# A change to a kernel

A Trainium2 kernel in raw Bass. Each change is traced through the code before it is run; then its result is given, and at the end why.

## The inputs

From the reference program:

~~~python
kernel_name = 'mk_adj_preln_d1_adj_r2_e95156'
_drawn_inputs = setup_inputs
def setup_inputs(seed: int=0):
    np.random.seed(seed)
    _w = jnp.asarray
    def _rec_inputs():
        import jax
        import jax.numpy as jnp
        _gk = jax.random.key(seed)
        x = -0.0005207 + 1.001 * jax.random.normal(jax.random.fold_in(_gk, 1), (4096, 128), jnp.float32)
        _w = (1.0 + jnp.arange(4096, dtype=jnp.float32)) ** (-0.5)
        _w = _w / _w.mean()
        _pij = jnp.clip(0.000488281 * _w[:, None] * _w[None, :], 0.0, 1.0)
        _a = jax.random.uniform(jax.random.fold_in(_gk, 2), (4096, 4096)) < _pij
        _a = jnp.logical_or(_a, jnp.eye(4096, dtype=bool))
        _af = _a.astype(jnp.float32)
        _af = _af * jax.random.uniform(jax.random.fold_in(_gk, 3), (4096, 4096), jnp.float32, 0.05, 1)
        adj = _af
        return (x, adj)
    x, adj = _rec_inputs()
    def _L0_gnn_setup():
        import jax, jax.numpy as jnp
        import numpy as np
        N = 4096
        D = 128
        L = 3
        def _cxin_conv(x, a, eps, W, b):
            ax = a @ x
            h = ax + (1.0 + eps[0]) * ax
            for i in range(L):
                h = jax.nn.relu(h @ W[i].T + b[i])
            return h
        key = jax.random.key(seed)
        ks = jax.random.split(key, 8)
        s = 1.0 / np.sqrt(D)
        return {'x1': jax.random.normal(ks[0], (N, D), jnp.float32), 'x2': jax.random.normal(ks[1], (N, D), jnp.float32), 'G1': jax.random.uniform(ks[2], (N, N), jnp.float32), 'G2': jax.random.uniform(ks[3], (N, N), jnp.float32), 'eps1': jnp.zeros((1,), jnp.float32), 'eps2': jnp.zeros((1,), jnp.float32), 'W1': jax.random.normal(ks[4], (L, D, D), jnp.float32) * s, 'b1': jnp.zeros((L, D), jnp.float32), 'W2': jax.random.normal(ks[5], (L, D, D), jnp.float32) * s, 'b2': jnp.zeros((L, D), jnp.float32), 'Wm': jax.random.normal(ks[6], (D, 2 * D), jnp.float32) * (1.0 / np.sqrt(2 * D)), 'bm': jnp.zeros((D,), jnp.float32)}
    _L0_gnn_all = _L0_gnn_setup()
    _L0_gnn_in = {k: v for k, v in _L0_gnn_all.items() if k in ('x2', 'eps1', 'eps2', 'W1', 'b1', 'W2', 'b2', 'Wm', 'bm')}
    del _L0_gnn_all
    return {'x': x, 'adj': adj, 'L0_gnn_x2': _L0_gnn_in['x2'], 'L0_gnn_eps1': _L0_gnn_in['eps1'], 'L0_gnn_eps2': _L0_gnn_in['eps2'], 'L0_gnn_W1': _L0_gnn_in['W1'], 'L0_gnn_b1': _L0_gnn_in['b1'], 'L0_gnn_W2': _L0_gnn_in['W2'], 'L0_gnn_b2': _L0_gnn_in['b2'], 'L0_gnn_Wm': _L0_gnn_in['Wm'], 'L0_gnn_bm': _L0_gnn_in['bm']}
def setup_inputs(seed=0):
    import zlib
    import numpy as np
    out = dict(_drawn_inputs(seed))
    spreads = {'L0_gnn_b1': (0.0, 0.1), 'L0_gnn_b2': (0.0, 0.1), 'L0_gnn_bm': (0.0, 0.1)}
    factors = {}
    for name, (base, spread) in spreads.items():
        noise = np.random.default_rng([zlib.crc32(name.encode()), seed]).standard_normal(out[name].shape)
        drawn = base * np.exp(spread * noise) if base else spread * noise
        out[name] = jnp.asarray(drawn.astype(out[name].dtype))
    for name, factor in factors.items():
        out[name] = (out[name] * factor).astype(out[name].dtype)
    return out
~~~

## The kernel

This version passes the check below.

~~~python
from contextlib import ExitStack
import concourse.bass as bass
from concourse import mybir
def gnn_layer_kernel(nc, adj_tiles, x_tiles, x2_tiles, x_t, w_t, bias_t, eps, out_t):
    F32 = mybir.dt.float32
    F32R = mybir.dt.float32r
    ALU = mybir.AluOpType
    ACT = mybir.ActivationFunctionType
    UNITS_ALL, P, UNIT_COLS = adj_tiles.shape
    D = x_t.shape[0]
    N = x_t.shape[1]
    CW = 512
    JB = UNIT_COLS // CW
    CHUNKS = N // CW
    U = UNITS_ALL // CHUNKS
    BLOCKS = N // P
    RING = 4
    LAYERS = 3
    STEPS = LAYERS + 1
    MATS = 2 * LAYERS + 2
    LN_EPS = 1e-5
    BRANCH_ORDER = (1, 0)
    FIRST_BRANCH = BRANCH_ORDER[0]
    assert U % RING == 0 and U == 8
    FINE_LOADS = 3
    FINE_SIGNALS = JB - 1
    X_SLOTS = 4
    WARM_UP = 12
    LAYER_AFTER = {1: 0, 3: 1, 5: 2}
    MERGE_AFTER = 6
    OPERAND_AFTER = {1: 0, 3: 1, 5: 2, 7: 3}
    LAST = CHUNKS - 1
    LAST_LAYER_AFTER = {0: 0, 1: 1, 2: 2}
    LAST_MERGE_AFTER = 3
    LAST_OPERAND_AFTER = {1: 0, 3: 1, 4: 2, 5: 3}
    SPLIT_FROM = 4
    ACT_QUARTERS, DVE_QUARTERS = (0, 2), (1, 3)
    QUARTERS = 4
    QUARTER = CW // QUARTERS
    with ExitStack() as ctx:
        def sb(name, shape, dt=F32):
            return ctx.enter_context(nc.sbuf_tensor(name, shape, dt))
        def bank(name):
            return ctx.enter_context(nc.psum_tensor(name, [P, CW], F32))
        def sem(name):
            return ctx.enter_context(nc.semaphore(name))
        adj_raw = sb("adj_raw", [P, RING, UNIT_COLS])
        adj_hi = sb("adj_hi", [P, RING, UNIT_COLS], F32R)
        adj_lo = sb("adj_lo", [P, RING, UNIT_COLS], F32R)
        feat_hi = sb("feat_hi", [P, 2, BLOCKS, D], F32R)
        feat_lo = sb("feat_lo", [P, 2, BLOCKS, D], F32R)
        x_rows = sb("x_rows", [P, X_SLOTS, JB, D])
        x2_rows = sb("x2_rows", [P, X_SLOTS, JB, D])
        stats = sb("stats", [P, JB, 6])
        mean_var = sb("mean_var", [P, JB, 2])
        var_eps = sb("var_eps", [P, JB])
        std = sb("std", [P, JB])
        rstd0 = sb("rstd0", [P, JB])
        newton = sb("newton", [P, JB])
        rstd = sb("rstd", [P, JB])
        shift = sb("shift", [P, JB])
        w_raw = sb("w_raw", [P, MATS, D])
        w_hi = sb("w_hi", [P, MATS, D], F32R)
        w_lo = sb("w_lo", [P, MATS, D], F32R)
        bias = sb("bias", [P, MATS - 1])
        eps_sb = sb("eps_sb", [P, 2])
        ax_scale = sb("ax_scale", [P, 2])
        root_of_zero = sb("root_of_zero", [P, 1])
        zeros = sb("zeros", [P, CW], mybir.dt.bfloat16)
        act_f = sb("act_f", [P, 2, CW])
        act_hi = sb("act_hi", [P, 2, CW], F32R)
        act_lo = sb("act_lo", [P, 2, CW], F32R)
        x_res = sb("x_res", [P, CW])
        y_sb = sb("y_sb", [P, CW])
        acc = [bank(f"acc{b}") for b in range(2)]
        hidden = [bank(f"hidden{b}") for b in range(2)]
        merged = bank("merged")
        hidden_quarter = [hidden[0], bank("hidden_quarter1"), hidden[1], bank("hidden_quarter3")]
        merged_pair = [merged, bank("merged_pair")]
        raw_loaded = [sem(f"raw_loaded{s}") for s in range(RING)]
        fine_loaded = [sem(f"fine_loaded{s}") for s in range(FINE_LOADS * FINE_SIGNALS)]
        x_loaded = [sem(f"x_loaded{s}") for s in range(X_SLOTS)]
        x2_loaded = [sem(f"x2_loaded{s}") for s in range(X_SLOTS)]
        w_loaded = sem("w_loaded")
        bias_loaded = sem("bias_loaded")
        eps_loaded = sem("eps_loaded")
        res_loaded = sem("res_loaded")
        out_stored = sem("out_stored")
        hi_made = sem("hi_made")
        lo_made = sem("lo_made")
        fine_hi_made = sem("fine_hi_made")
        fine_lo_made = sem("fine_lo_made")
        zeros_made = sem("zeros_made")
        unit_used = sem("unit_used")
        stats_step = sem("stats_step")
        var_made = sem("var_made")
        std_made = sem("std_made")
        rstd_made = sem("rstd_made")
        feat1_hi_made = sem("feat1_hi_made")
        relu_made = sem("relu_made")
        feat2_hi_made = sem("feat2_hi_made")
        feat1_lo_made = sem("feat1_lo_made")
        feat2_lo_made = sem("feat2_lo_made")
        w_hi_made = sem("w_hi_made")
        w_lo_made = sem("w_lo_made")
        scale_made = sem("scale_made")
        first_acc_done = sem("first_acc_done")
        hidden_done = [sem(f"hidden_done{b}") for b in range(2)]
        act_hi_made = [sem(f"act_hi_made{b}") for b in range(2)]
        act_f_made = [sem(f"act_f_made{b}") for b in range(2)]
        act_lo_made = [sem(f"act_lo_made{b}") for b in range(2)]
        merged_done = sem("merged_done")
        y_made = sem("y_made")
        quarter_f_made = [sem(f"quarter_f_made{q}") for q in range(QUARTERS)]
        quarter_done = [sem(f"quarter_done{q}") for q in range(QUARTERS)]
        pair_y_made = [sem(f"pair_y_made{p}") for p in range(2)]
        pair_stored = [sem(f"pair_stored{p}") for p in range(2)]
        def f32(ap):
            return ap.bitcast(F32)
        def quarter(q):
            return slice(q * QUARTER, (q + 1) * QUARTER)
        def pair(p):
            return slice(2 * p * QUARTER, 2 * (p + 1) * QUARTER)
        first, late = BRANCH_ORDER
        block = ctx.enter_context(nc.Block())
        @block.sync
        def _(sp):
            def load_unit(c, u):
                if not (isinstance(c, int) and c * U + u < RING):
                    sp.wait_ge(lo_made, c * U + (u + 1 - RING))
                sp.dma_start(adj_raw[:, u % RING, :], adj_tiles[c * U + u]).then_inc(raw_loaded[u % RING], 16)
            def load_x(u):
                if u >= X_SLOTS:
                    sp.wait_ge(feat1_lo_made, u + 1 - X_SLOTS)
                sp.dma_start(x_rows[:, u % X_SLOTS], x_tiles[u]).then_inc(x_loaded[u % X_SLOTS], 16)
            for u in range(U):
                load_x(u)
                if u >= X_SLOTS:
                    sp.wait_ge(feat2_lo_made, u + 1 - X_SLOTS)
                sp.dma_start(x2_rows[:, u % X_SLOTS], x2_tiles[u]).then_inc(x2_loaded[u % X_SLOTS], 16)
                if u < FINE_LOADS:
                    for j in range(JB):
                        cols = slice(j * CW, (j + 1) * CW)
                        done = fine_loaded[u * FINE_SIGNALS + j] if j < FINE_SIGNALS else raw_loaded[u]
                        sp.dma_start(adj_raw[:, u, cols], adj_tiles[u][:, cols]).then_inc(done, 16)
                else:
                    load_unit(0, u)
                if u == U - 2:
                    sp.dma_start(w_raw[:, :, :], w_t).then_inc(w_loaded, 16)
                    sp.dma_start(bias[:, :], bias_t).then_inc(bias_loaded, 16)
                    sp.dma_start(eps_sb[:, :], eps.partition_broadcast(P)).then_inc(eps_loaded, 16)
            with sp.Fori(1, CHUNKS) as c:
                for u in range(U):
                    load_unit(c, u)
            sp.wait_ge(pair_y_made[0], 1)
            sp.dma_start(out_t[:, N - CW:N - 2 * QUARTER], y_sb[:, pair(0)]).then_inc(pair_stored[0], 16)
            sp.wait_ge(pair_stored[0], 16)
            sp.wait_ge(pair_stored[1], 16)
        @block.gpsimd
        def _(pool):
            for u in range(U):
                rows = slice(u * JB, (u + 1) * JB)
                pool.wait_ge(x2_loaded[u % X_SLOTS], 16 * (u // X_SLOTS + 1))
                pool.wait_ge(feat2_hi_made, u + 1)
                nc.gpsimd.tensor_tensor(feat_lo[:, 1, rows, :], x2_rows[:, u % X_SLOTS], f32(feat_hi[:, 1, rows, :]),
                                        ALU.subtract).then_inc(feat2_lo_made, 1)
                pool.wait_ge(feat1_hi_made, u + 1)
                pool.wait_ge(relu_made, u + 1)
                nc.gpsimd.tensor_tensor(feat_lo[:, 0, rows, :], x_rows[:, u % X_SLOTS], f32(feat_hi[:, 0, rows, :]),
                                        ALU.subtract).then_inc(feat1_lo_made, 1)
            pool.wait_ge(w_loaded, 16)
            nc.gpsimd.tensor_copy(w_hi[:, :, :], w_raw[:, :, :]).then_inc(w_hi_made, 1)
            pool.wait_ge(w_hi_made, 1)
            nc.gpsimd.tensor_tensor(w_lo[:, :, :], w_raw[:, :, :], f32(w_hi[:, :, :]),
                                    ALU.subtract).then_inc(w_lo_made, 1)
            pool.dma_start(x_res[:, :], x_t[:, 0:CW]).then_inc(res_loaded, 16)
            with pool.Fori(0, CHUNKS - 1) as c:
                pool.wait_ge(y_made, c + 1)
                pool.dma_start(out_t[:, bass.ds(c * CW, CW)], y_sb[:, :]).then_inc(out_stored, 16)
                pool.wait_ge(out_stored, 16 * (c + 1))
                pool.dma_start(x_res[:, :], x_t[:, bass.ds(c * CW + CW, CW)]).then_inc(res_loaded, 16)
            pool.wait_ge(out_stored, 16 * (CHUNKS - 1))
        @block.scalar
        def _(act):
            def high_of_unit(c, u):
                act.wait_ge(raw_loaded[u % RING], 16 * (c * (U // RING) + (u // RING + 1)))
                if not (isinstance(c, int) and c * U + u < RING):
                    act.wait_ge(unit_used, c * U + (u + 1 - RING))
                nc.scalar.activation(adj_hi[:, u % RING, :], adj_raw[:, u % RING, :], ACT.Copy).then_inc(hi_made, 1)
            def source(m, k, b):
                if k > 0:
                    act.wait_ge(hidden_done[b], m * LAYERS + k)
                    return hidden[b], dict(func=ACT.Relu, bias=bias[:, b * LAYERS + k - 1:b * LAYERS + k])
                if b == FIRST_BRANCH:
                    act.wait_ge(first_acc_done, m + 1)
                else:
                    act.wait_ge(unit_used, m * U + U)
                return acc[b], dict(func=ACT.Identity, scale=ax_scale[:, b:b + 1])
            def branch_operand(m, k, b):
                src, how = source(m, k, b)
                nc.scalar.activation(act_hi[:, b, :], src[:, :], **how).then_inc(act_hi_made[b], 1)
                nc.scalar.activation(act_f[:, b, :], src[:, :], **how).then_inc(act_f_made[b], 1)
            def operand(m, k):
                for b in BRANCH_ORDER:
                    branch_operand(m, k, b)
            def fine_high(u, j):
                slot, cols = u % RING, slice(j * CW, (j + 1) * CW)
                last = j == FINE_SIGNALS
                if u < FINE_LOADS and not last:
                    act.wait_ge(fine_loaded[u * FINE_SIGNALS + j], 16)
                else:
                    act.wait_ge(raw_loaded[slot], 16 * (u // RING + 1))
                if u >= RING:
                    act.wait_ge(unit_used, u + 1 - RING)
                nc.scalar.activation(adj_hi[:, slot, cols], adj_raw[:, slot, cols], ACT.Copy).then_inc(
                    hi_made if last else fine_hi_made, 1)
            def high_of_x2(u):
                act.wait_ge(x2_loaded[u % X_SLOTS], 16 * (u // X_SLOTS + 1))
                nc.scalar.activation(feat_hi[:, 1, u * JB:(u + 1) * JB, :], x2_rows[:, u % X_SLOTS],
                                     ACT.Copy).then_inc(feat2_hi_made, 1)
            def std_of_x(u):
                act.wait_ge(var_made, u + 1)
                nc.scalar.activation(std[:, :], var_eps[:, :], ACT.Sqrt).then_inc(std_made, 1)
            def rectify(u):
                act.wait_ge(rstd_made, u + 1)
                for j in range(JB):
                    xs = x_rows[:, u % X_SLOTS, j, :]
                    last = nc.scalar.activation(xs, xs, ACT.Relu, bias=shift[:, j:j + 1], scale=rstd[:, j:j + 1])
                last.then_inc(relu_made, 1)
                act.wait_ge(relu_made, u + 1)
                nc.scalar.activation(feat_hi[:, 0, u * JB:(u + 1) * JB, :], x_rows[:, u % X_SLOTS],
                                     ACT.Copy).then_inc(feat1_hi_made, 1)
            act.wait_ge(zeros_made, 1)
            nc.scalar.activation(root_of_zero[:, :], zeros[:, 0:1], ACT.Sqrt)
            for u in range(U):
                high_of_x2(u)
                std_of_x(u)
                for j in range(JB):
                    fine_high(u, j)
                rectify(u)
            act.wait_ge(bias_loaded, 16)
            act.wait_ge(scale_made, 1)
            with act.Fori(1, LAST) as c:
                for u in range(U):
                    high_of_unit(c, u)
                    if u in OPERAND_AFTER:
                        operand(c - 1, OPERAND_AFTER[u])
            for u in range(U):
                high_of_unit(LAST, u)
                if u in LAST_OPERAND_AFTER:
                    operand(LAST - 1, LAST_OPERAND_AFTER[u])
            for k in range(STEPS):
                branch_operand(LAST, k, first)
            act.wait_ge(unit_used, CHUNKS * U)
            for q in range(QUARTERS):
                nc.scalar.activation(act_f[:, late, quarter(q)], acc[late][:, quarter(q)], ACT.Identity,
                                     scale=ax_scale[:, late:late + 1]).then_inc(quarter_f_made[q], 1)
            for l in range(LAYERS):
                for q in ACT_QUARTERS:
                    act.wait_ge(quarter_done[q], l + 1)
                    nc.scalar.activation(act_f[:, late, quarter(q)], hidden_quarter[q][:, 0:QUARTER], ACT.Relu,
                                         bias=bias[:, late * LAYERS + l:late * LAYERS + l + 1]).then_inc(
                                             quarter_f_made[q], 1)
            act.wait_ge(pair_y_made[1], 1)
            act.dma_start(out_t[:, N - 2 * QUARTER:N], y_sb[:, pair(1)]).then_inc(pair_stored[1], 16)
            act.wait_ge(pair_stored[1], 16)
        @block.vector
        def _(dve):
            chain = [0]
            def step(ins):
                chain[0] += 1
                ins.then_inc(stats_step, 1)
                dve.wait_ge(stats_step, chain[0])
            def low_of_unit(c, u):
                dve.wait_ge(raw_loaded[u % RING], 16 * (c * (U // RING) + (u // RING + 1)))
                dve.wait_ge(hi_made, c * U + (u + 1))
                if not (isinstance(c, int) and c * U + u < RING):
                    dve.wait_ge(unit_used, c * U + (u + 1 - RING))
                nc.vector.tensor_tensor(adj_lo[:, u % RING, :], adj_raw[:, u % RING, :], f32(adj_hi[:, u % RING, :]),
                                        ALU.subtract).then_inc(lo_made, 1)
            def low_of_branch(m, k, b):
                dve.wait_ge(act_hi_made[b], m * STEPS + (k + 1))
                dve.wait_ge(act_f_made[b], m * STEPS + (k + 1))
                nc.vector.tensor_tensor(act_lo[:, b, :], act_f[:, b, :], f32(act_hi[:, b, :]),
                                        ALU.subtract).then_inc(act_lo_made[b], 1)
            def low_of_operand(m, k):
                for b in BRANCH_ORDER:
                    low_of_branch(m, k, b)
            def result(m):
                dve.wait_ge(merged_done, m + 1)
                dve.wait_ge(res_loaded, 16 * (m + 1))
                nc.vector.scalar_tensor_tensor(y_sb[:, :], merged[:, :], bias[:, MATS - 2:MATS - 1], x_res[:, :],
                                               ALU.add, ALU.add).then_inc(y_made, 1)
            def variances(u):
                dve.wait_ge(x_loaded[u % X_SLOTS], 16 * (u // X_SLOTS + 1))
                for j in range(JB):
                    last = nc.vector.bn_stats(stats[:, j, :], x_rows[:, u % X_SLOTS, j, :])
                step(last)
                for j in range(JB):
                    last = nc.vector.bn_aggr(mean_var[:, j, :], stats[:, j, :])
                step(last)
                nc.vector.tensor_scalar(var_eps[:, :], mean_var[:, :, 1], LN_EPS, None, ALU.add).then_inc(var_made, 1)
            def scale_and_shift(u):
                r0, nt = rstd0[:, :], newton[:, :]
                dve.wait_ge(std_made, u + 1)
                step(nc.vector.reciprocal(r0, std[:, :]))
                step(nc.vector.tensor_tensor(nt, r0, r0, ALU.mult))
                step(nc.vector.scalar_tensor_tensor(nt, nt, -0.5, var_eps[:, :], ALU.mult, ALU.mult))
                step(nc.vector.scalar_tensor_tensor(rstd[:, :], nt, 1.5, r0, ALU.add, ALU.mult))
                nc.vector.scalar_tensor_tensor(shift[:, :], mean_var[:, :, 0], -1.0, rstd[:, :],
                                               ALU.mult, ALU.mult).then_inc(rstd_made, 1)
            def fine_low(u, j):
                slot, cols = u % RING, slice(j * CW, (j + 1) * CW)
                last = j == FINE_SIGNALS
                if u < FINE_LOADS and not last:
                    dve.wait_ge(fine_loaded[u * FINE_SIGNALS + j], 16)
                else:
                    dve.wait_ge(raw_loaded[slot], 16 * (u // RING + 1))
                if last:
                    dve.wait_ge(hi_made, u + 1)
                else:
                    dve.wait_ge(fine_hi_made, u * FINE_SIGNALS + j + 1)
                if u >= RING:
                    dve.wait_ge(unit_used, u + 1 - RING)
                nc.vector.tensor_tensor(adj_lo[:, slot, cols], adj_raw[:, slot, cols], f32(adj_hi[:, slot, cols]),
                                        ALU.subtract).then_inc(lo_made if last else fine_lo_made, 1)
            nc.vector.memset(zeros[:, :], 0.0).then_inc(zeros_made, 1)
            for u in range(U):
                variances(u)
                scale_and_shift(u)
                for j in range(JB):
                    fine_low(u, j)
            dve.wait_ge(eps_loaded, 16)
            dve.wait_ge(bias_loaded, 16)
            nc.vector.tensor_scalar(ax_scale[:, :], eps_sb[:, :], 1.0, 1.0, ALU.add, ALU.add).then_inc(scale_made, 1)
            with dve.Fori(1, LAST) as c:
                for u in range(U):
                    low_of_unit(c, u)
                    if u in OPERAND_AFTER:
                        low_of_operand(c - 1, OPERAND_AFTER[u])
                result(c - 1)
            for u in range(U):
                low_of_unit(LAST, u)
                if u in LAST_OPERAND_AFTER:
                    low_of_operand(LAST - 1, LAST_OPERAND_AFTER[u])
            result(LAST - 1)
            for k in range(STEPS):
                low_of_branch(LAST, k, first)
            for l in range(LAYERS):
                for q in DVE_QUARTERS:
                    dve.wait_ge(quarter_done[q], l + 1)
                    nc.vector.tensor_scalar(act_f[:, late, quarter(q)], hidden_quarter[q][:, 0:QUARTER],
                                            bias[:, late * LAYERS + l:late * LAYERS + l + 1], 0.0,
                                            ALU.add, ALU.max).then_inc(quarter_f_made[q], 1)
            dve.wait_ge(res_loaded, 16 * CHUNKS)
            for p in range(2):
                for q in (2 * p, 2 * p + 1):
                    dve.wait_ge(quarter_done[q], LAYERS + 1)
                nc.vector.scalar_tensor_tensor(y_sb[:, pair(p)], merged_pair[p][:, 0:2 * QUARTER],
                                               bias[:, MATS - 2:MATS - 1], x_res[:, pair(p)],
                                               ALU.add, ALU.add).then_inc(pair_y_made[p], 1)
        @block.tensor
        def _(pe):
            def product(out, lhs_hi, lhs_lo, rhs_hi, rhs_lo, start, stop, lo_ready):
                nc.tensor.matmul(out, lhs_lo, rhs_hi, start=start, stop=False)
                nc.tensor.matmul(out, lhs_hi, rhs_hi, start=False, stop=False)
                if lo_ready is not None:
                    pe.wait_ge(*lo_ready)
                return nc.tensor.matmul(out, lhs_hi, rhs_lo, start=False, stop=stop)
            def columns(u, j):
                return u % RING, slice(j * CW, (j + 1) * CW)
            def first_aggregate(u, b):
                fine = b == FIRST_BRANCH
                pe.wait_ge(feat2_hi_made if b else feat1_hi_made, u + 1)
                if not fine:
                    pe.wait_ge(hi_made, u + 1)
                for j in range(JB):
                    if fine and j < FINE_SIGNALS:
                        pe.wait_ge(fine_hi_made, u * FINE_SIGNALS + j + 1)
                    elif fine:
                        pe.wait_ge(hi_made, u + 1)
                    s, cols = columns(u, j)
                    nc.tensor.matmul(acc[b][:, :], feat_hi[:, b, u * JB + j, :], adj_hi[:, s, cols],
                                     start=(u == 0 and j == 0), stop=False)
                pe.wait_ge(feat2_lo_made if b else feat1_lo_made, u + 1)
                for j in range(JB):
                    s, cols = columns(u, j)
                    nc.tensor.matmul(acc[b][:, :], feat_lo[:, b, u * JB + j, :], adj_hi[:, s, cols],
                                     start=False, stop=False)
                if not fine:
                    pe.wait_ge(lo_made, u + 1)
                for j in range(JB):
                    if fine and j < FINE_SIGNALS:
                        pe.wait_ge(fine_lo_made, u * FINE_SIGNALS + j + 1)
                    elif fine:
                        pe.wait_ge(lo_made, u + 1)
                    s, cols = columns(u, j)
                    last = nc.tensor.matmul(acc[b][:, :], feat_hi[:, b, u * JB + j, :], adj_lo[:, s, cols],
                                            start=False, stop=(u == U - 1 and j == JB - 1))
                signal(u, b, last)
            def aggregate(c, u, b):
                if u == 0:
                    pe.wait_ge(act_f_made[b], (c - 1) * STEPS + 1)
                pe.wait_ge(hi_made, c * U + (u + 1))
                for j in range(JB):
                    s, cols = columns(u, j)
                    last = product(acc[b][:, :], feat_hi[:, b, u * JB + j, :], feat_lo[:, b, u * JB + j, :],
                                   adj_hi[:, s, cols], adj_lo[:, s, cols],
                                   start=(u == 0 and j == 0), stop=(u == U - 1 and j == JB - 1),
                                   lo_ready=(lo_made, c * U + (u + 1)) if j == 0 else None)
                signal(u, b, last)
            def signal(u, b, last):
                if b != FIRST_BRANCH:
                    last.then_inc(unit_used, 1)
                elif u == U - 1:
                    last.then_inc(first_acc_done, 1)
            def branch_layer(m, l, b):
                w = b * LAYERS + l
                pe.wait_ge(act_hi_made[b], m * STEPS + (l + 1))
                pe.wait_ge(act_f_made[b], m * STEPS + (l + 1))
                product(hidden[b][:, :], w_hi[:, w, :], w_lo[:, w, :], act_hi[:, b, :], act_lo[:, b, :],
                        start=True, stop=True,
                        lo_ready=(act_lo_made[b], m * STEPS + (l + 1))).then_inc(hidden_done[b], 1)
            def layer(m, l):
                if l == 0:
                    pe.wait_ge(w_hi_made, 1)
                    pe.wait_ge(w_lo_made, 1)
                for b in BRANCH_ORDER:
                    branch_layer(m, l, b)
            def merge(m):
                for b in BRANCH_ORDER:
                    w = 2 * LAYERS + b
                    pe.wait_ge(act_hi_made[b], m * STEPS + STEPS)
                    last = product(merged[:, :], w_hi[:, w, :], w_lo[:, w, :], act_hi[:, b, :], act_lo[:, b, :],
                                   start=(b == BRANCH_ORDER[0]), stop=(b == BRANCH_ORDER[1]), lo_ready=(act_lo_made[b], m * STEPS + STEPS))
                last.then_inc(merged_done, 1)
            def last_merge_of_first():
                w, ready = 2 * LAYERS + first, LAST * STEPS + STEPS
                pe.wait_ge(act_hi_made[first], ready)
                for p in range(2):
                    product(merged_pair[p][:, 0:2 * QUARTER], w_hi[:, w, :], w_lo[:, w, :], act_hi[:, first, pair(p)],
                            act_lo[:, first, pair(p)], start=True, stop=False,
                            lo_ready=(act_lo_made[first], ready) if p == 0 else None)
            def quarter_layer(l, q):
                pe.wait_ge(quarter_f_made[q], l + 1)
                nc.tensor.matmul(hidden_quarter[q][:, 0:QUARTER], w_raw[:, late * LAYERS + l, :],
                                 act_f[:, late, quarter(q)], start=True, stop=True).then_inc(quarter_done[q], 1)
            def quarter_merge(q):
                pe.wait_ge(quarter_f_made[q], LAYERS + 1)
                at = (q % 2) * QUARTER
                nc.tensor.matmul(merged_pair[q // 2][:, at:at + QUARTER], w_raw[:, 2 * LAYERS + late, :],
                                 act_f[:, late, quarter(q)], start=False, stop=(q % 2 == 1)).then_inc(quarter_done[q], 1)
            pe.wait_ge(zeros_made, 1)
            for _ in range(WARM_UP):
                nc.tensor.matmul(merged[:, :], zeros[:, 0:P], zeros[:, :], start=True, stop=True)
            for u in range(U):
                for b in BRANCH_ORDER:
                    first_aggregate(u, b)
            with pe.Fori(1, LAST) as c:
                for u in range(U):
                    for b in BRANCH_ORDER:
                        aggregate(c, u, b)
                    if u in LAYER_AFTER:
                        layer(c - 1, LAYER_AFTER[u])
                    if u == MERGE_AFTER:
                        merge(c - 1)
            for u in range(SPLIT_FROM):
                for b in BRANCH_ORDER:
                    aggregate(LAST, u, b)
                if u in LAST_LAYER_AFTER:
                    layer(LAST - 1, LAST_LAYER_AFTER[u])
                if u == LAST_MERGE_AFTER:
                    merge(LAST - 1)
            for u in range(SPLIT_FROM, U):
                aggregate(LAST, u, first)
            for u in range(SPLIT_FROM, U):
                aggregate(LAST, u, late)
                if u < U - 1:
                    branch_layer(LAST, u - SPLIT_FROM, first)
            last_merge_of_first()
            for l in range(LAYERS):
                for q in range(QUARTERS):
                    quarter_layer(l, q)
            for q in range(QUARTERS):
                quarter_merge(q)
def kernel(x, adj, L0_gnn_x2, L0_gnn_eps1, L0_gnn_eps2, L0_gnn_W1, L0_gnn_b1, L0_gnn_W2, L0_gnn_b2, L0_gnn_Wm,
           L0_gnn_bm):
    import numpy as np
    import concourse.bacc as bacc
    from concourse import mybir
    from concourse.bass_utils import run_bass_kernel_spmd
    P, CW, JB = 128, 512, 4
    x, adj, x2 = np.asarray(x), np.asarray(adj), np.asarray(L0_gnn_x2)
    n, d = x.shape
    units = n // (P * JB)
    def rows(a):
        return np.ascontiguousarray(a.reshape(units, JB, P, d).transpose(0, 2, 1, 3))
    adj_tiles = adj.reshape(n // CW, CW, units, JB, P).transpose(0, 2, 4, 3, 1)
    ins = {
        "adj_tiles": adj_tiles.reshape(n // CW * units, P, JB * CW),
        "x_tiles": rows(x),
        "x2_tiles": rows(x2),
        "x_t": x.T,
        "w_t": np.concatenate([np.asarray(L0_gnn_W1).transpose(2, 0, 1), np.asarray(L0_gnn_W2).transpose(2, 0, 1),
                               np.asarray(L0_gnn_Wm).reshape(d, 2, d).transpose(2, 1, 0)], axis=1),
        "bias_t": np.concatenate([np.asarray(L0_gnn_b1), np.asarray(L0_gnn_b2),
                                  np.asarray(L0_gnn_bm).reshape(1, d)]).T,
        "eps": np.concatenate([np.asarray(L0_gnn_eps1), np.asarray(L0_gnn_eps2)]),
    }
    ins = {k: np.ascontiguousarray(v) for k, v in ins.items()}
    nc = bacc.Bacc("TRN2", target_bir_lowering=False, num_devices=1)
    aps = {k: nc.dram_tensor(k, v.shape, mybir.dt.from_np(v.dtype), kind="ExternalInput").ap() for k, v in ins.items()}
    out_t = nc.dram_tensor("out_t", (d, n), mybir.dt.float32, kind="ExternalOutput").ap()
    gnn_layer_kernel(nc, out_t=out_t, **aps)
    r = run_bass_kernel_spmd(nc, [ins], core_ids=[0])
    return r.results[0]["out_t"].T
~~~

## The check

Each version is built for the chip and then run in the instruction-level simulator with its race detector on. The run must end, and the outputs must be finite and agree with the reference within bounds. A version can fail by a data race, a semaphore race, a deadlock, NaN or inf, wrong values, a read of memory that it has not written, or a refusal by the build. The simulator fills memory that was never written with NaN and refuses most reads of bytes that still belong to an earlier tile. The race detector takes semaphore waits and drains, with what follows from them, as order. Queue order serves between TensorE's matmuls and transposes, except in the row-tile case below; on another engine it does not order a compute instruction's write after an earlier compute instruction's read, whatever the distance. It also counts as data races, when nothing orders them, two engines on one PSUM bank and 32-partition quadrant, reads included; two matmuls from different row tiles of one tiling mode into one bank and quadrant; and two Pool instructions in which different Q7 cores both read or both write the same 16 partitions, the cores being counted from each operand's start partition. A wait on an engine's compute instruction covers its earlier compute instructions. Most reads of SBUF or PSUM bytes last written under another tensor's name are refused, padding included.

## Change 1, to the kernel above

~~~diff
--- before.py
+++ after.py
@@ -22,13 +22,21 @@
     BRANCH_ORDER = (1, 0)
     FIRST_BRANCH = BRANCH_ORDER[0]
     assert U % RING == 0 and U == 8
-    FINE_LOADS = 3
+    FINE_LOADS = 2
     FINE_SIGNALS = JB - 1
     X_SLOTS = 4
-    WARM_UP = 12
+    WARM_UP = 15
+    FILLERS = 2
+    OPENING = [(u, c) for u in range(U - 2) for c in range(2)]
+    OPENING += [(u, c) for c in range(2) for u in (U - 2, U - 1)]
+    USED_AFTER = [OPENING.index((U - 1, c)) + 1 for c in range(2)]
+    TURN = 2
     LAYER_AFTER = {1: 0, 3: 1, 5: 2}
     MERGE_AFTER = 6
     OPERAND_AFTER = {1: 0, 3: 1, 5: 2, 7: 3}
+    TURN_LAYER_AFTER = {0: (0, 2), 2: (1, 0), 3: (1, 1), 4: (1, 2)}
+    TURN_MERGE_AFTER = {1: 0, 5: 1}
+    TURN_OPERAND_AFTER = {3: (0, 2), 4: (0, 3), 5: (1, 0), 6: (1, 1), 7: (1, 2)}
     LAST = CHUNKS - 1
     LAST_LAYER_AFTER = {0: 0, 1: 1, 2: 2}
     LAST_MERGE_AFTER = 3
@@ -75,7 +83,8 @@
         acc = [bank(f"acc{b}") for b in range(2)]
         hidden = [bank(f"hidden{b}") for b in range(2)]
         merged = bank("merged")
-        hidden_quarter = [hidden[0], bank("hidden_quarter1"), hidden[1], bank("hidden_quarter3")]
+        second_acc = [bank(f"second_acc{b}") for b in range(2)]
+        hidden_quarter = [hidden[0], second_acc[0], hidden[1], second_acc[1]]
         merged_pair = [merged, bank("merged_pair")]
         raw_loaded = [sem(f"raw_loaded{s}") for s in range(RING)]
         fine_loaded = [sem(f"fine_loaded{s}") for s in range(FINE_LOADS * FINE_SIGNALS)]
@@ -126,30 +135,34 @@
         @block.sync
         def _(sp):
             def load_unit(c, u):
-                if not (isinstance(c, int) and c * U + u < RING):
-                    sp.wait_ge(lo_made, c * U + (u + 1 - RING))
+                sp.wait_ge(lo_made, c * U + (u + 1 - RING))
                 sp.dma_start(adj_raw[:, u % RING, :], adj_tiles[c * U + u]).then_inc(raw_loaded[u % RING], 16)
             def load_x(u):
                 if u >= X_SLOTS:
                     sp.wait_ge(feat1_lo_made, u + 1 - X_SLOTS)
                 sp.dma_start(x_rows[:, u % X_SLOTS], x_tiles[u]).then_inc(x_loaded[u % X_SLOTS], 16)
-            for u in range(U):
-                load_x(u)
+            def load_x2(u):
                 if u >= X_SLOTS:
                     sp.wait_ge(feat2_lo_made, u + 1 - X_SLOTS)
                 sp.dma_start(x2_rows[:, u % X_SLOTS], x2_tiles[u]).then_inc(x2_loaded[u % X_SLOTS], 16)
-                if u < FINE_LOADS:
+            for s, (u, c) in enumerate(OPENING):
+                if c == 0:
+                    load_x2(u)
+                    load_x(u)
+                if s < FINE_LOADS:
                     for j in range(JB):
                         cols = slice(j * CW, (j + 1) * CW)
-                        done = fine_loaded[u * FINE_SIGNALS + j] if j < FINE_SIGNALS else raw_loaded[u]
-                        sp.dma_start(adj_raw[:, u, cols], adj_tiles[u][:, cols]).then_inc(done, 16)
+                        done = fine_loaded[s * FINE_SIGNALS + j] if j < FINE_SIGNALS else raw_loaded[s]
+                        sp.dma_start(adj_raw[:, s, cols], adj_tiles[c * U + u][:, cols]).then_inc(done, 16)
                 else:
-                    load_unit(0, u)
-                if u == U - 2:
+                    if s >= RING:
+                        sp.wait_ge(lo_made, s + 1 - RING)
+                    sp.dma_start(adj_raw[:, s % RING, :], adj_tiles[c * U + u]).then_inc(raw_loaded[s % RING], 16)
+                if s == len(OPENING) - 4:
                     sp.dma_start(w_raw[:, :, :], w_t).then_inc(w_loaded, 16)
                     sp.dma_start(bias[:, :], bias_t).then_inc(bias_loaded, 16)
                     sp.dma_start(eps_sb[:, :], eps.partition_broadcast(P)).then_inc(eps_loaded, 16)
-            with sp.Fori(1, CHUNKS) as c:
+            with sp.Fori(TURN, CHUNKS) as c:
                 for u in range(U):
                     load_unit(c, u)
             sp.wait_ge(pair_y_made[0], 1)
@@ -168,11 +181,6 @@
                 pool.wait_ge(relu_made, u + 1)
                 nc.gpsimd.tensor_tensor(feat_lo[:, 0, rows, :], x_rows[:, u % X_SLOTS], f32(feat_hi[:, 0, rows, :]),
                                         ALU.subtract).then_inc(feat1_lo_made, 1)
-            pool.wait_ge(w_loaded, 16)
-            nc.gpsimd.tensor_copy(w_hi[:, :, :], w_raw[:, :, :]).then_inc(w_hi_made, 1)
-            pool.wait_ge(w_hi_made, 1)
-            nc.gpsimd.tensor_tensor(w_lo[:, :, :], w_raw[:, :, :], f32(w_hi[:, :, :]),
-                                    ALU.subtract).then_inc(w_lo_made, 1)
             pool.dma_start(x_res[:, :], x_t[:, 0:CW]).then_inc(res_loaded, 16)
             with pool.Fori(0, CHUNKS - 1) as c:
                 pool.wait_ge(y_made, c + 1)
@@ -184,8 +192,7 @@
         def _(act):
             def high_of_unit(c, u):
                 act.wait_ge(raw_loaded[u % RING], 16 * (c * (U // RING) + (u // RING + 1)))
-                if not (isinstance(c, int) and c * U + u < RING):
-                    act.wait_ge(unit_used, c * U + (u + 1 - RING))
+                act.wait_ge(unit_used, c * U + (u + 1 - RING))
                 nc.scalar.activation(adj_hi[:, u % RING, :], adj_raw[:, u % RING, :], ACT.Copy).then_inc(hi_made, 1)
             def source(m, k, b):
                 if k > 0:
@@ -194,8 +201,10 @@
                 if b == FIRST_BRANCH:
                     act.wait_ge(first_acc_done, m + 1)
                 else:
-                    act.wait_ge(unit_used, m * U + U)
-                return acc[b], dict(func=ACT.Identity, scale=ax_scale[:, b:b + 1])
+                    act.wait_ge(unit_used, USED_AFTER[m] if isinstance(m, int) and m < TURN else m * U + U)
+                if isinstance(m, int) and m == 1:
+                    act.wait_ge(merged_done, 1)
+                return (second_acc if isinstance(m, int) and m == 1 else acc)[b], dict(func=ACT.Identity, scale=ax_scale[:, b:b + 1])
             def branch_operand(m, k, b):
                 src, how = source(m, k, b)
                 nc.scalar.activation(act_hi[:, b, :], src[:, :], **how).then_inc(act_hi_made[b], 1)
@@ -203,17 +212,20 @@
             def operand(m, k):
                 for b in BRANCH_ORDER:
                     branch_operand(m, k, b)
-            def fine_high(u, j):
-                slot, cols = u % RING, slice(j * CW, (j + 1) * CW)
-                last = j == FINE_SIGNALS
-                if u < FINE_LOADS and not last:
-                    act.wait_ge(fine_loaded[u * FINE_SIGNALS + j], 16)
-                else:
-                    act.wait_ge(raw_loaded[slot], 16 * (u // RING + 1))
-                if u >= RING:
-                    act.wait_ge(unit_used, u + 1 - RING)
-                nc.scalar.activation(adj_hi[:, slot, cols], adj_raw[:, slot, cols], ACT.Copy).then_inc(
+            def fine_high(s, j):
+                cols, last = slice(j * CW, (j + 1) * CW), j == FINE_SIGNALS
+                act.wait_ge(raw_loaded[s] if last else fine_loaded[s * FINE_SIGNALS + j], 16)
+                nc.scalar.activation(adj_hi[:, s, cols], adj_raw[:, s, cols], ACT.Copy).then_inc(
                     hi_made if last else fine_hi_made, 1)
+            def high_of_opening(s):
+                if s < FINE_LOADS:
+                    for j in range(JB):
+                        fine_high(s, j)
+                    return
+                act.wait_ge(raw_loaded[s % RING], 16 * (s // RING + 1))
+                if s >= RING:
+                    act.wait_ge(unit_used, s + 1 - RING)
+                nc.scalar.activation(adj_hi[:, s % RING, :], adj_raw[:, s % RING, :], ACT.Copy).then_inc(hi_made, 1)
             def high_of_x2(u):
                 act.wait_ge(x2_loaded[u % X_SLOTS], 16 * (u // X_SLOTS + 1))
                 nc.scalar.activation(feat_hi[:, 1, u * JB:(u + 1) * JB, :], x2_rows[:, u % X_SLOTS],
@@ -232,15 +244,35 @@
                                      ACT.Copy).then_inc(feat1_hi_made, 1)
             act.wait_ge(zeros_made, 1)
             nc.scalar.activation(root_of_zero[:, :], zeros[:, 0:1], ACT.Sqrt)
-            for u in range(U):
+            for u in range(U - 2):
                 high_of_x2(u)
                 std_of_x(u)
-                for j in range(JB):
-                    fine_high(u, j)
+                high_of_opening(2 * u)
+                high_of_opening(2 * u + 1)
                 rectify(u)
+            for u in (U - 2, U - 1):
+                high_of_x2(u)
+                std_of_x(u)
+                high_of_opening(OPENING.index((u, 0)))
+            for u in (U - 2, U - 1):
+                rectify(u)
+            for u in (U - 2, U - 1):
+                high_of_opening(OPENING.index((u, 1)))
+            act.wait_ge(w_loaded, 16)
+            nc.scalar.activation(w_hi[:, :, :], w_raw[:, :, :], ACT.Copy).then_inc(w_hi_made, 1)
             act.wait_ge(bias_loaded, 16)
             act.wait_ge(scale_made, 1)
-            with act.Fori(1, LAST) as c:
+            branch_operand(0, 0, first)
+            high_of_unit(TURN, 0)
+            branch_operand(0, 0, late)
+            high_of_unit(TURN, 1)
+            operand(0, 1)
+            for u in range(2, U):
+                high_of_unit(TURN, u)
+                if u in TURN_OPERAND_AFTER:
+                    operand(*TURN_OPERAND_AFTER[u])
+            operand(1, STEPS - 1)
+            with act.Fori(TURN + 1, LAST) as c:
                 for u in range(U):
                     high_of_unit(c, u)
                     if u in OPERAND_AFTER:
@@ -274,8 +306,7 @@
             def low_of_unit(c, u):
                 dve.wait_ge(raw_loaded[u % RING], 16 * (c * (U // RING) + (u // RING + 1)))
                 dve.wait_ge(hi_made, c * U + (u + 1))
-                if not (isinstance(c, int) and c * U + u < RING):
-                    dve.wait_ge(unit_used, c * U + (u + 1 - RING))
+                dve.wait_ge(unit_used, c * U + (u + 1 - RING))
                 nc.vector.tensor_tensor(adj_lo[:, u % RING, :], adj_raw[:, u % RING, :], f32(adj_hi[:, u % RING, :]),
                                         ALU.subtract).then_inc(lo_made, 1)
             def low_of_branch(m, k, b):
@@ -309,31 +340,58 @@
                 step(nc.vector.scalar_tensor_tensor(rstd[:, :], nt, 1.5, r0, ALU.add, ALU.mult))
                 nc.vector.scalar_tensor_tensor(shift[:, :], mean_var[:, :, 0], -1.0, rstd[:, :],
                                                ALU.mult, ALU.mult).then_inc(rstd_made, 1)
-            def fine_low(u, j):
-                slot, cols = u % RING, slice(j * CW, (j + 1) * CW)
-                last = j == FINE_SIGNALS
-                if u < FINE_LOADS and not last:
-                    dve.wait_ge(fine_loaded[u * FINE_SIGNALS + j], 16)
+            def fine_low(s, j):
+                cols, last = slice(j * CW, (j + 1) * CW), j == FINE_SIGNALS
+                dve.wait_ge(raw_loaded[s] if last else fine_loaded[s * FINE_SIGNALS + j], 16)
+                if last:
+                    dve.wait_ge(hi_made, s + 1)
                 else:
-                    dve.wait_ge(raw_loaded[slot], 16 * (u // RING + 1))
-                if last:
-                    dve.wait_ge(hi_made, u + 1)
-                else:
-                    dve.wait_ge(fine_hi_made, u * FINE_SIGNALS + j + 1)
-                if u >= RING:
-                    dve.wait_ge(unit_used, u + 1 - RING)
-                nc.vector.tensor_tensor(adj_lo[:, slot, cols], adj_raw[:, slot, cols], f32(adj_hi[:, slot, cols]),
+                    dve.wait_ge(fine_hi_made, s * FINE_SIGNALS + j + 1)
+                nc.vector.tensor_tensor(adj_lo[:, s, cols], adj_raw[:, s, cols], f32(adj_hi[:, s, cols]),
                                         ALU.subtract).then_inc(lo_made if last else fine_lo_made, 1)
+            def low_of_opening(s):
+                if s < FINE_LOADS:
+                    for j in range(JB):
+                        fine_low(s, j)
+                    return
+                dve.wait_ge(raw_loaded[s % RING], 16 * (s // RING + 1))
+                dve.wait_ge(hi_made, s + 1)
+                if s >= RING:
+                    dve.wait_ge(unit_used, s + 1 - RING)
+                nc.vector.tensor_tensor(adj_lo[:, s % RING, :], adj_raw[:, s % RING, :], f32(adj_hi[:, s % RING, :]),
+                                        ALU.subtract).then_inc(lo_made, 1)
             nc.vector.memset(zeros[:, :], 0.0).then_inc(zeros_made, 1)
-            for u in range(U):
+            for u in range(U - 2):
                 variances(u)
                 scale_and_shift(u)
-                for j in range(JB):
-                    fine_low(u, j)
+                low_of_opening(2 * u)
+                low_of_opening(2 * u + 1)
+            for u in (U - 2, U - 1):
+                variances(u)
+                scale_and_shift(u)
+                low_of_opening(OPENING.index((u, 0)))
+            for u in (U - 2, U - 1):
+                low_of_opening(OPENING.index((u, 1)))
+            dve.wait_ge(w_hi_made, 1)
+            nc.vector.tensor_tensor(w_lo[:, :, :], w_raw[:, :, :], f32(w_hi[:, :, :]),
+                                    ALU.subtract).then_inc(w_lo_made, 1)
             dve.wait_ge(eps_loaded, 16)
             dve.wait_ge(bias_loaded, 16)
             nc.vector.tensor_scalar(ax_scale[:, :], eps_sb[:, :], 1.0, 1.0, ALU.add, ALU.add).then_inc(scale_made, 1)
-            with dve.Fori(1, LAST) as c:
+            low_of_branch(0, 0, first)
+            low_of_unit(TURN, 0)
+            low_of_branch(0, 0, late)
+            low_of_unit(TURN, 1)
+            low_of_operand(0, 1)
+            for u in range(2, U):
+                low_of_unit(TURN, u)
+                if u in TURN_OPERAND_AFTER:
+                    if TURN_OPERAND_AFTER[u] == (1, 0):
+                        result(0)
+                    low_of_operand(*TURN_OPERAND_AFTER[u])
+            low_of_operand(1, STEPS - 1)
+            result(1)
+            with dve.Fori(TURN + 1, LAST) as c:
                 for u in range(U):
                     low_of_unit(c, u)
                     if u in OPERAND_AFTER:
@@ -367,40 +425,57 @@
                 if lo_ready is not None:
                     pe.wait_ge(*lo_ready)
                 return nc.tensor.matmul(out, lhs_hi, rhs_lo, start=False, stop=stop)
+            def idle_products(n):
+                for _ in range(n):
+                    nc.tensor.matmul(merged[:, :], zeros[:, 0:P], zeros[:, :], start=True, stop=True)
             def columns(u, j):
                 return u % RING, slice(j * CW, (j + 1) * CW)
-            def first_aggregate(u, b):
-                fine = b == FIRST_BRANCH
+            def opening_bank(c, b):
+                return (second_acc if c else acc)[b]
+            def fine_aggregate(s, b):
+                u, c = OPENING[s]
+                out = opening_bank(c, b)
                 pe.wait_ge(feat2_hi_made if b else feat1_hi_made, u + 1)
-                if not fine:
-                    pe.wait_ge(hi_made, u + 1)
-                for j in range(JB):
-                    if fine and j < FINE_SIGNALS:
-                        pe.wait_ge(fine_hi_made, u * FINE_SIGNALS + j + 1)
-                    elif fine:
-                        pe.wait_ge(hi_made, u + 1)
-                    s, cols = columns(u, j)
-                    nc.tensor.matmul(acc[b][:, :], feat_hi[:, b, u * JB + j, :], adj_hi[:, s, cols],
+                for j in range(JB):
+                    if j < FINE_SIGNALS:
+                        pe.wait_ge(fine_hi_made, s * FINE_SIGNALS + j + 1)
+                    else:
+                        pe.wait_ge(hi_made, s + 1)
+                    slot, cols = columns(s, j)
+                    nc.tensor.matmul(out[:, :], feat_hi[:, b, u * JB + j, :], adj_hi[:, slot, cols],
                                      start=(u == 0 and j == 0), stop=False)
+                    if s == 0 and b == first:
+                        idle_products(FILLERS)
+                for j in range(JB):
+                    if j < FINE_SIGNALS:
+                        pe.wait_ge(fine_lo_made, s * FINE_SIGNALS + j + 1)
+                    else:
+                        pe.wait_ge(lo_made, s + 1)
+                    slot, cols = columns(s, j)
+                    nc.tensor.matmul(out[:, :], feat_hi[:, b, u * JB + j, :], adj_lo[:, slot, cols],
+                                     start=False, stop=False)
                 pe.wait_ge(feat2_lo_made if b else feat1_lo_made, u + 1)
                 for j in range(JB):
-                    s, cols = columns(u, j)
-                    nc.tensor.matmul(acc[b][:, :], feat_lo[:, b, u * JB + j, :], adj_hi[:, s, cols],
-                                     start=False, stop=False)
-                if not fine:
-                    pe.wait_ge(lo_made, u + 1)
-                for j in range(JB):
-                    if fine and j < FINE_SIGNALS:
-                        pe.wait_ge(fine_lo_made, u * FINE_SIGNALS + j + 1)
-                    elif fine:
-                        pe.wait_ge(lo_made, u + 1)
-                    s, cols = columns(u, j)
-                    last = nc.tensor.matmul(acc[b][:, :], feat_hi[:, b, u * JB + j, :], adj_lo[:, s, cols],
-                                            start=False, stop=(u == U - 1 and j == JB - 1))
+                    slot, cols = columns(s, j)
+                    last = nc.tensor.matmul(out[:, :], feat_lo[:, b, u * JB + j, :], adj_hi[:, slot, cols],
+                                            start=False, stop=False)
+                signal(u, b, last)
+            def opening_aggregate(s, b):
+                u, c = OPENING[s]
+                out = opening_bank(c, b)
+                pe.wait_ge(hi_made, s + 1)
+                pe.wait_ge(feat2_hi_made if b else feat1_hi_made, u + 1)
+                pe.wait_ge(feat2_lo_made if b else feat1_lo_made, u + 1)
+                for j in range(JB):
+                    slot, cols = columns(s, j)
+                    last = product(out[:, :], feat_hi[:, b, u * JB + j, :], feat_lo[:, b, u * JB + j, :],
+                                   adj_hi[:, slot, cols], adj_lo[:, slot, cols],
+                                   start=False, stop=(u == U - 1 and j == JB - 1),
+                                   lo_ready=(lo_made, s + 1) if j == 0 else None)
                 signal(u, b, last)
             def aggregate(c, u, b):
                 if u == 0:
-                    pe.wait_ge(act_f_made[b], (c - 1) * STEPS + 1)
+                    pe.wait_ge(act_f_made[b], 1 if isinstance(c, int) and c == TURN else (c - 1) * STEPS + 1)
                 pe.wait_ge(hi_made, c * U + (u + 1))
                 for j in range(JB):
                     s, cols = columns(u, j)
@@ -422,7 +497,7 @@
                         start=True, stop=True,
                         lo_ready=(act_lo_made[b], m * STEPS + (l + 1))).then_inc(hidden_done[b], 1)
             def layer(m, l):
-                if l == 0:
+                if isinstance(m, int) and m == 0 and l == 0:
                     pe.wait_ge(w_hi_made, 1)
                     pe.wait_ge(w_lo_made, 1)
                 for b in BRANCH_ORDER:
@@ -451,12 +526,24 @@
                 nc.tensor.matmul(merged_pair[q // 2][:, at:at + QUARTER], w_raw[:, 2 * LAYERS + late, :],
                                  act_f[:, late, quarter(q)], start=False, stop=(q % 2 == 1)).then_inc(quarter_done[q], 1)
             pe.wait_ge(zeros_made, 1)
-            for _ in range(WARM_UP):
-                nc.tensor.matmul(merged[:, :], zeros[:, 0:P], zeros[:, :], start=True, stop=True)
+            idle_products(WARM_UP)
+            for s in range(0, len(OPENING), 2):
+                for b in BRANCH_ORDER:
+                    for at in (s, s + 1):
+                        if at < FINE_LOADS:
+                            fine_aggregate(at, b)
+                        else:
+                            opening_aggregate(at, b)
+                    if s == len(OPENING) - 2:
+                        layer(0, 0 if b == first else 1)
             for u in range(U):
                 for b in BRANCH_ORDER:
-                    first_aggregate(u, b)
-            with pe.Fori(1, LAST) as c:
+                    aggregate(TURN, u, b)
+                if u in TURN_LAYER_AFTER:
+                    layer(*TURN_LAYER_AFTER[u])
+                if u in TURN_MERGE_AFTER:
+                    merge(TURN_MERGE_AFTER[u])
+            with pe.Fori(TURN + 1, LAST) as c:
                 for u in range(U):
                     for b in BRANCH_ORDER:
                         aggregate(c, u, b)
~~~

### Trace

1. The diff, in order.
   - Constants: `FINE_LOADS` becomes 2; `OPENING`, `USED_AFTER`, `TURN` and the TURN tables are added.
   - PSUM: `second_acc[0..1]` replace the separate quarter banks.
   - SP: x2 is loaded before x; `adj_raw` is filled in `OPENING` order; the loop starts at `TURN`.
   - Pool: the making of `w_hi` and `w_lo` is removed.
   - ACT: `source` changes its counts and bank; the opening order changes, with the rectifications of the last two units delayed; `w_hi` is made here; the TURN chunk is unrolled.
   - DVE: the opening order changes; `w_lo` is made here; TURN is unrolled.
   - PE: fillers, paired opening aggregates, and the TURN layers and merges.

2. Constants. `OPENING` is (0,0),(0,1)...(5,0),(5,1) for s=0..11, then s=12 (6,0), 13 (7,0), 14 (6,1), 15 (7,1). Its length is 16, so chunk 2 starts with unit 16, matching `c*U+u`. `USED_AFTER` = [14, 16]. Slots are s%4, and 16 is divisible by 4.

3. PSUM. acc 2, hidden 2, merged 1, second_acc 2, merged_pair 1: eight banks of 2 KiB, exactly the memory. The quarter aliases are reached only in the last chunk, whose `unit_used` wait follows all reads of `second_acc`.

4. Accumulation flags. s=0 starts `acc[b]` and s=1 starts `second_acc[b]` through `start=(u == 0 and j == 0)`; later opening products use start False. The fillers start groups only in `merged`. By the Trainium skill's page on PSUM, first_mm clears bits in its own bank and written quadrants only, so the open groups survive.

5. SP loads. At s=4 the wait is `lo_made` 1, and at s=15 it is 12. Is `adj_raw` free of its readers then? The DVE low of s-4 waited `hi_made` for s-4, so ACT's read is also complete. At c=2, u=0 the wait is 16+1-4=13, slot 0, whose previous unit is s=12. `raw_loaded[0]` then reaches 80 = 16*(2*2+1). Closed.

6. Does the opening ring deadlock? ACT at s=4 needs `unit_used` 1, which PE gives after branch 0 of s=0. That needs `feat1_hi_made` 1, and `rectify(0)` precedes s=4. At s=12 and s=13 ACT needs 9 and 10, from pair (8,9) with u=4, and `rectify(4)` is earlier. At s=14 and s=15 it needs 11 and 12, from pair (10,11) with u=5. PE pair (12,13) needs features of 6 and 7, made before ACT's s=14. No cycle.

7. The delayed rectification. ACT now issues for the tail:
   - `high_of_x2(6)`, `std_of_x(6)`, opening 12;
   - `high_of_x2(7)`, `std_of_x(7)`, opening 13;
   - `rectify(6)`, `rectify(7)`.

   DVE issues `variances(6)`, `scale_and_shift(6)`, low 12, `variances(7)`, `scale_and_shift(7)`, low 13. The buffers are `rstd = sb("rstd", [P, JB])` and `shift = sb("shift", [P, JB])`, one copy each, not indexed by u. Can unit 7's values land on unit 6's before ACT reads them?

8. Earlier units first. At u=3, `scale_and_shift(3)` waits `std_made` 4. ACT increments that in `std_of_x(3)`, after `rectify(2)` in its queue. A wait on an engine's compute instruction covers its earlier compute instructions, so the write of `rstd` follows unit 2's reads. This holds through u=6, because `rectify(5)` precedes `std_of_x(6)`.

9. At u=7 the DVE wait is `std_made` 8, incremented by `std_of_x(7)`, which comes before `rectify(6)` on ACT. After it DVE runs three steps on `rstd0` and `newton`, then writes `rstd`, then `shift`, raising `rstd_made` to 8. Each `step` waits only `stats_step`, DVE's own count.

10. Is some other wait a guard? ACT, before `rectify(6)`, waits `raw_loaded[1]` 64 and `unit_used` 10 for s=13, then `rstd_made` 7, met by unit 6. None depends on the write for unit 7. `variances(7)` waits `x_loaded[3]` 32, whose DMA waited `feat1_lo_made` 4, satisfied by unit 3. `low_of_opening(12)` waits `hi_made` 13, also ahead of `rectify(6)`. So nothing orders DVE's write of `rstd` or `shift` for u=7 with ACT's reads `bias=shift[:, j:j+1], scale=rstd[:, j:j+1]` for u=6, in either direction.

11. Consequence in timing: opening 13 on ACT covers 2048 columns, while the DVE operations are four columns wide. Unit 7's values are therefore likely in place before `rectify(6)`, and unit 6 would be normalised with the wrong rows' statistics. The detector meets the unordered write and read first.

12. Neighbour buffers: `var_eps` for 7 is written after `std_made` 7, so `std_of_x(6)` has read it; `std` for 7 is written after `rstd_made` is not waited on. Does DVE's reciprocal of unit 6's `std` precede that overwrite? `std_of_x(7)` waits `var_made` 8, from DVE after the waited steps of unit 6. Closed. `x_rows` slots 2 and 3 differ for 6 and 7 and are safe.

13. Weights. ACT writes `w_hi` after `w_loaded` 16; DVE waits `w_hi_made` 1, hence also the load. PE's `layer(0,0)` waits both products. Legal engines and SBUF operands; no GpSimd reader remains.

14. The turn. `layer(0,0)` follows branch 1 of s=14,15 and needs `act_hi_made[0]` 1. ACT's late operand needs `unit_used` 14, given by pair (12,13), and its earlier `high_of_unit(2,0)` needs 13. No cycle. `layer(0,2)` after u=0 waits for `operand(0,2)` after ACT's u=3, whose ring wait is 16, already given. `merge(0)` after u=1 needs the operand after ACT's u=4, ring wait 17, given at u=0. The m=1 layers at 2, 3, 4 need ring waits 18, 19, 20, all given before.

15. Is `merged` overwritten by `merge(1)` before `result(0)` reads it? Operand (1,3) follows `layer(1,2)`, whose lo wait is on DVE work after `result(0)`. Ordered. The `y_sb` rewrite in `result(1)` waits `res_loaded` 32, which follows `out_stored` 16.

16. Forecast: one fault stands, present on every schedule as an ordering gap: the single `rstd` and `shift` are rewritten for unit 7 with no order against `rectify(6)`. Wrong values would be its effect, but the race detector should report a data race first.

Verdict before the run: it fails with a data race (chance of passing: 3 in 100).

### Result

The version failed with a data race.

~~~text
RaceCondition: Single-core race (core 0)
WRITE(rstd) without proper synchronization with prior op READ(rstd) which is Activation instruction #68, but this WRITE is only synchronized with Activation instructions through #66.
Prior Instruction I-398 : ACT Activation wait:S[rstd_made]>=7 out=[dt.float32@x_rows_set+1024:[[2048, 128], [1, 128]]] in=[dt.float32@x_rows_set+1024:[[2048, 128], [1, 128]], dt.float32@shift_set:[[4, 128], [1, 1]], dt.float32@rstd_set:[[4, 128], [1, 1]], 0] func=ActivationFunctionType.Relu 
Current Instruction I-912 : DVE TensorScalarPtr wait:S[stats_step]>=47 out=[dt.float32@rstd_set:[[4, 128], [1, 4]]] in=[dt.float32@newton_set:[[4, 128], [1, 4]], 1.5, dt.float32@rstd0_set:[[4, 128], [1, 4]]] op0=AluOpType.add reverse0=False op1=AluOpType.mult reverse1=False apply_transpose=False is_tensor_scalar_addr=False is_scalar_tensor_tensor=True is_tensor_tensor_scan=False negate_second_output=False  update:S[stats_step]++1
~~~

## Trying a fix

Steps 9 and 10 found it: I-912 is DVE's unit-7 write of `rstd`, I-398 the `rectify(6)` read (Activation #68), ordered only through #66. `shift` has the same gap. Each needs a second copy chosen by `u % 2`, which preserves the delayed rectifications without another wait.

~~~diff
--- before.py
+++ after.py
@@ -66,6 +66,6 @@
         rstd0 = sb("rstd0", [P, JB])
         newton = sb("newton", [P, JB])
-        rstd = sb("rstd", [P, JB])
-        shift = sb("shift", [P, JB])
+        rstd = sb("rstd", [P, 2, JB])
+        shift = sb("shift", [P, 2, JB])
         w_raw = sb("w_raw", [P, MATS, D])
         w_hi = sb("w_hi", [P, MATS, D], F32R)
@@ -238,5 +238,6 @@
                 for j in range(JB):
                     xs = x_rows[:, u % X_SLOTS, j, :]
-                    last = nc.scalar.activation(xs, xs, ACT.Relu, bias=shift[:, j:j + 1], scale=rstd[:, j:j + 1])
+                    last = nc.scalar.activation(xs, xs, ACT.Relu, bias=shift[:, u % 2, j:j + 1],
+                                                scale=rstd[:, u % 2, j:j + 1])
                 last.then_inc(relu_made, 1)
                 act.wait_ge(relu_made, u + 1)
@@ -338,6 +339,6 @@
                 step(nc.vector.tensor_tensor(nt, r0, r0, ALU.mult))
                 step(nc.vector.scalar_tensor_tensor(nt, nt, -0.5, var_eps[:, :], ALU.mult, ALU.mult))
-                step(nc.vector.scalar_tensor_tensor(rstd[:, :], nt, 1.5, r0, ALU.add, ALU.mult))
-                nc.vector.scalar_tensor_tensor(shift[:, :], mean_var[:, :, 0], -1.0, rstd[:, :],
+                step(nc.vector.scalar_tensor_tensor(rstd[:, u % 2, :], nt, 1.5, r0, ALU.add, ALU.mult))
+                nc.vector.scalar_tensor_tensor(shift[:, u % 2, :], mean_var[:, :, 0], -1.0, rstd[:, u % 2, :],
                                                ALU.mult, ALU.mult).then_inc(rstd_made, 1)
             def fine_low(s, j):
~~~

Unit 7 writes copy 1, last read by `rectify(5)`, which precedes `std_of_x(7)` on ACT; `std_made` 8 therefore orders the reuse. Unit 6 keeps copy 0, last read by `rectify(4)`. The copies add 32 bytes per partition and no semaphore count changes, so no new deadlock arises. The remaining risk is a fault later in the unrolled turn that this race hid; the ring, bank and operand counts there appear to close. Chance of passing: 88 in 100.

The patched version passed the check.

The run confirms the patched order in the simulator; it was not run on a chip. The patch cures the fault: `rstd_made` 8 now announces a copy that `rectify(6)` does not read, and DVE's write of copy 1 may still run at the same time as those reads of copy 0. It gives up 32 bytes per partition and no part of the change. The `shift` copies are needed by the same order, but no run tested them alone.

## Why change 1 failed

The deciding rule comes from the check: a wait on an engine's compute instruction covers its earlier compute instructions. By itself it covers none that are queued after it. In the earlier kernel `rectify(u)` stood before `std_of_x(u + 1)` in ACT's queue, so the next unit's `std_made` also covered those reads. The Trainium skill's architecture page calls unsynchronised access to one memory by parallel engines a real hazard. A chip could normalise unit 6 with unit 7's statistics (not run).

The trace in hindsight. The forecast was right. Step 9 decided it, step 8 explains why units up to 6 were safe, and step 10 ruled out the other waits. Step 11, that unit 7's values are "likely in place", is a timing guess that no run shows: the message reports a missing order, and no wrong value was printed. The patched version ran to the end with ACT's order unchanged, which agrees with the findings of no cycle in steps 6 and 14.

To carry over. When a change delays one engine's read of a single, unindexed buffer past that engine's signal for the next iteration, check whether the other engine's rewrite waits only on that earlier signal.
